# A change to a kernel

A Trainium2 kernel in raw Bass. Each change is traced through the code before it is run; then its result is given, and at the end why.

## The inputs

From the reference program:

~~~python
kernel_name = 'mk_metaformer_d2_conv_nchw512_r4_996d38'
~~~

The reference program's inputs, by name, type and shape:

~~~text
x: float32 [2, 128, 16, 16]
L0_conv_norm_w: float32 [128]
L0_conv_norm_b: float32 [128]
L0_conv_in_proj_w: float32 [512, 128]
L0_conv_conv_w: float32 [256, 1, 4]
L0_conv_conv_b: float32 [256]
L0_conv_x_proj_w: float32 [40, 256]
L0_conv_dt_proj_w: float32 [256, 8]
L0_conv_dt_proj_b: float32 [256]
L0_conv_A_log: float32 [256, 16]
L0_conv_D: float32 [256]
L0_conv_out_proj_w: float32 [128, 256]
L0_ffn_gate_w: float32 [128, 8]
L0_ffn_w1: float32 [8, 128, 512]
L0_ffn_b1: float32 [8, 512]
L0_ffn_w2: float32 [8, 512, 128]
L0_ffn_b2: float32 [8, 128]
L0_ffn_ln_g: float32 [128]
L0_ffn_ln_b: float32 [128]
L1_conv_A: float32 [16]
L1_ffn_W_gate: float32 [128, 16]
L1_ffn_W1: float32 [16, 128, 256]
L1_ffn_W2: float32 [16, 256, 128]
~~~

## The kernel

This version passes the check below. Parts that the changes do not touch are left out, as marked.

~~~python
from contextlib import ExitStack
import numpy as np
import concourse.bass as bass
from concourse import mybir
F32 = mybir.dt.float32
F32R = mybir.dt.float32r
BF16 = mybir.dt.bfloat16
ALU = mybir.AluOpType
ACT = mybir.ActivationFunctionType
AX = mybir.AxisListType
NB = 2
C = 128
H = 16
T = 256
TT = T // 128
DI = 256
DC = DI // 128
NS = 16
TAPS = 4
DTR = 8
BC = 2 * NS
SPLIT = 3
XP = SPLIT * BC + DTR
DT0 = SPLIT * BC
EXPERTS = (8, 16)
# ... lines 26 to 30 left out
RING = 2
PAIR = 2
NP = NS // PAIR
PASSES = 2 * NB
ACC = TT * UNITS
COLS = {}
_at = 0
for _name, _width in (("in_w", 2 * DI), ("out_w", DC * C), ("xproj", DC * (DTR + BC)), ("conv_b", DC), ("conv_w", DC * TAPS),
                      ("a_log", DC * NS), ("d_skip", DC), ("norm_w", 1), ("norm_b", 1), ("ln_g", 1),
                      ("ln_b", 1), ("gate0", EXPERTS[0]), ("gate1", EXPERTS[1]), ("b1", UNITS * UC)):
    COLS[_name] = (_at, _at + _width)
    _at += _width
PACKED = _at
SEMS = """
x_loaded params_loaded rows_loaded decay_loaded b2_loaded w1_0_loaded w2_0_loaded w1_1_loaded w2_1_loaded
# ... lines 46 to 54 stand in the diff
out_ps out_sb out_stored
""".split()
def bass_metaformer(nc, x, packed, dt_rows, w1_0, w2_0, b2, decay, w1_1, w2_1, out):
    with ExitStack() as ctx:
        def sb(name, shape, dt=F32):
            return ctx.enter_context(nc.sbuf_tensor(name, shape, dt))
        def per_batch(name, shape, dt=F32):
            return [sb(f"{name}_{b}", shape, dt) for b in range(NB)]
# ... lines 63 to 72 left out
        sel_id = sb("sel_id", [SPLIT * BC, BC], BF16)
        sel = sb("sel", [SPLIT * BC, BC * 128], BF16)
        neg_half = sb("neg_half", [128, 1])
        xproj_w = sb("xproj_w", [128, DC, XP])
        outw_half = sb("outw_half", [128, DC * C])
        a_neg = sb("a_neg", [128, DC * NS])
        diag_d = sb("diag_d", [128, DC, 128])
        x_tok = sb("x_tok", [128, NB * TT, C])
        xs_a = sb("xs_a", [128, NB * TT, C])
        xs_b = sb("xs_b", [128, NB * TT, C])
        xs = sb("xs", [C, NB, T])
        u2 = sb("u2", [128, DC, NB, T])
        th_u = sb("th_u", [128, DC, NB, T])
# ... lines 86 to 91 stand in the diff
        dtr = sb("dtr", [128, NB, T])
        dt_e = th_u
        dt_l = u2
        dt_w = sz2
        dt = sb("dt", [128, DC, NB, T])
        dtx = per_batch("dtx", [128, DC, T])
        da = [sb(f"da_{p}", [128, PAIR, DC, T]) for p in range(RING)]
# ... lines 99 to 102 left out
        yz = dtx
        stats = per_batch("stats", [128, TT, 6])
        mv = per_batch("mv", [128, TT, 2])
        veps = per_batch("veps", [128, TT])
        rstd = per_batch("rstd", [128, TT])
        rstd_b = per_batch("rstd_b", [128, TT])
        norm_a = per_batch("norm_a", [128, TT, C])
        norm_b = per_batch("norm_b", [128, TT, C])
        t_tok = per_batch("t_tok", [128, TT, C])
        xn_tok = per_batch("xn_tok", [128, TT, C])
        xg_tok = per_batch("xg_tok", [128, TT, C])
        x_full = per_batch("x_full", [C, T])
        x_hi = per_batch("x_hi", [C, T], F32R)
        x_lo = per_batch("x_lo", [C, T], F32R)
        mx = per_batch("mx", [128, TT])
        z_sub = [[sb(f"z_sub_{l}_{b}", [128, TT, EXPERTS[l]]) for b in range(NB)] for l in range(2)]
# ... lines 119 to 123 left out
        top2 = per_batch("top2", [128, TT, 8])
# ... lines 125 to 131 left out
        acc = [sb(f"acc_{k}", [128, TT, C]) for k in range(2 * NB)]
# ... lines 133 to 135 left out
        b_ps, h_ps, o_ps = banks("b_ps", RING), banks("h_ps", RING), banks("o_ps", RING)
# ... lines 137 to 139 left out
        y_sum = [a.rearrange("p (c t) -> p c t", c=DC) for a in y_bank]
        xt_ps = xin_ps = [b_ps[:, 0, :], b_ps[:, 1, :]]
        xs_ps = z_ps = [h_ps[:, 0, :], h_ps[:, 1, :]]
        xd_ps = [o_ps[:, 0, :], m_ps]
        dt_ps = [o_ps[:, 1, :], y_ps]
        def halves(bank):
            return bank.rearrange("p (c t) -> p c t", c=DC)
# ... lines 147 to 157 stand in the diff
            singles = min(len(groups) + len(groups) % RING, end)
            for k in range(singles):
                plan.append((*work, k, k + 1))
                plan += [(name, layer, b) for name in (groups[k] if k < len(groups) else [])]
            return plan + ([(*work, singles, end)] if singles < end else [])
# ... lines 163 to 170 stand in the diff
        plan += between(("experts", 0, 0), UNITS, in_experts, 0, 1)[1:]
        plan += between(("experts", 0, 1), UNITS, mixer, 1, 0)
        plan += between(("experts", 1, 0), UNITS, mixer, 1, 1)
        plan += between(("experts", 1, 1), UNITS, [["store_t"], ["store"]], 1, 0)
        plan += [("store_t", 1, 1), ("store", 1, 1)]
        @block.sync
        def _(sp):
            sp.dma_start(x_cm[:], x).then_inc(s["x_loaded"], 16)
            sp.dma_start(par[:], packed).then_inc(s["params_loaded"], 16)
            sp.dma_start(dtw[DT0:DT0 + DTR + 1, :], dt_rows).then_inc(s["rows_loaded"], 16)
# ... lines 181 to 194 left out
                sp.wait_ge(s["out_sb"], b + 1)
                sp.dma_start(out[:, b, :], out_sb[b][:]).then_inc(s["out_stored"], 16)
            sp.wait_ge(s["out_stored"], 16 * NB)
        @block.gpsimd
        def _(pool):
            chain = [0]
            def link(ins):
# ... lines 202 to 210 stand in the diff
                                    pattern=[[-1, 128]], channel_multiplier=1).then_inc(s["ident_ready"], 1)
            link(nc.gpsimd.memset(neg_half[:], -0.5))
            link(nc.gpsimd.memset(sel_id[:], 0.0))
            for j in range(SPLIT):
                link(nc.gpsimd.affine_select(out=sel_id[:], in_=sel_id[:], compare_op=ALU.not_equal, fill=1.0,
                                             base=-BC * j, pattern=[[-1, BC]], channel_multiplier=1))
            link(nc.gpsimd.memset(dtr[DT0:DT0 + 32, :, :], 1.0))
            for b in range(NB):
                link(nc.gpsimd.memset(da[b][:, :, :, 0:1], 0.0))
                link(nc.gpsimd.memset(top2[b][:], -1.0))
                for layer in range(2):
                    link(nc.gpsimd.memset(prob[layer][b][:], -1.0))
            def constants_2():
                pool.wait_ge(s["params_loaded"], 16)
                link(nc.gpsimd.tensor_scalar(outw_half[:], col("out_w"), 0.5, None, ALU.mult))
                pool.sem_inc(s["outw_ready"], 1)
                pool.wait_ge(s["a_exp"], 1)
                nc.gpsimd.tensor_scalar(a_neg[:], a_neg[:], -1.0, None, ALU.mult).then_inc(s["a_ready"], 1)
                nc.gpsimd.tensor_scalar(sel[:].rearrange("k (n m) -> k n m", m=128),
                                        sel_id[:].rearrange("k (n o) -> k n o", o=1).to_broadcast([SPLIT * BC, BC, 128]),
                                        1.0, None, ALU.mult).then_inc(s["sel_ready"], 1)
            def scan(b, k0, k1):
                def pair(k, p):
                    m = k + NP * b
                    pool.wait_ge(s["h_done"], m + (1 + RING))
                    pool.wait_ge(s["cb_done"], m + (1 + RING))
                    pool.wait_ge(s["y_done"], m + 1)
                    nc.gpsimd.tensor_tensor(hc[p][:], hs[p][:],
                                            cb[p][:].rearrange("p i (o t) -> p i o t", o=1).to_broadcast([128, PAIR, DC, T]),
                                            ALU.mult).then_inc(s["hc_done"], 1)
                repeat(pool, k0, k1, pair)
            def low_part(k, u, p):
                layer = k // NB
                pool.wait_ge(s[f"w1_{layer}_loaded"], 32)
                pool.wait_ge(s["w1_hi_done"], u + (UNITS * k + 1))
                nc.gpsimd.tensor_tensor(w1_lo[p][:], w1[layer][:, bass.ds(u * UW, UW)], w1_hi[p][:].bitcast(F32),
                                        ALU.subtract).then_inc(s["w1_staged"], 1)
            def experts(layer, b, u0, u1):
                k = NB * layer + b
                end = min(u1, UNITS - RING)
                if u0 < end:
                    repeat(pool, u0 + RING, end + RING, lambda u, p: low_part(k, u, p))
# ... lines 253 to 280 stand in the diff
            def link(ins):
                chain[0] += 1
                ins.then_inc(s["act_chain"], 1)
                act.wait_ge(s["act_chain"], chain[0])
            act.sem_inc(s["cb_done"], RING)
            act.sem_inc(s["gelu_done"], RING)
            def constants():
                act.wait_ge(s["params_loaded"], 16)
                nc.scalar.activation(a_neg[:], col("a_log"), ACT.Exp).then_inc(s["a_exp"], 1)
            def conv(b):
                act.wait_ge(s["xin_ps"], b + 1)
                taps = col("conv_w").rearrange("p (c k) -> p c k", c=DC)
                for c in range(DC):
                    nc.scalar.activation(u2[:, c, b, :], halves(xin_ps[b])[:, c, :], ACT.Identity,
                                         scale=taps[:, c, TAPS - 1:TAPS], bias=col("conv_b")[:, c:c + 1]).then_inc(s["tap_ready"], 1)
            def silu(b):
                act.wait_ge(s["u_ready"], DC * (b + 1))
                nc.scalar.activation(th_u[:, :, b, :], u2[:, :, b, :], ACT.Tanh, scale=0.5).then_inc(s["th_u"], 1)
                act.wait_ge(s["z_ps"], b + 1)
                nc.scalar.activation(th_z[:, :, b, :], halves(z_ps[b]), ACT.Tanh, scale=0.5).then_inc(s["th_z"], 1)
            def x_proj(b):
                act.wait_ge(s["xdbl_ps"], b + 1)
                nc.scalar.activation(dtr[DT0:XP, b, :], xd_ps[b][DT0:XP, 0:T], ACT.Copy).then_inc(s["dtr_ready"], 1)
                nc.scalar.activation(parts[:, b, :], xd_ps[b][0:SPLIT * BC, 0:T], ACT.Copy).then_inc(s["high_ready"], 1)
                if b == NB - 1:
                    for u in range(RING):
                        high_part(0, u, u)
            def softplus(b):
                act.wait_ge(s["dt_ps"], b + 1)
                link(nc.scalar.activation(dt_w[:, :, b, :], halves(dt_ps[b]), ACT.Abs))
                nc.scalar.activation(dt_e[:, :, b, :], dt_w[:, :, b, :], ACT.Exp, scale=-1.0).then_inc(s["exp_dt"], 1)
# ... lines 312 to 317 stand in the diff
                    act.wait_ge(s["h_done"], m + 1)
                    for i in range(PAIR):
                        for c in range(DC):
                            ins = nc.scalar.activation(da[p][:, i, c, 1:T], dt[:, c, b, 1:T], ACT.Exp,
                                                       scale=a_neg[:, bass.ds(k * PAIR + (c * NS + i), 1)])
                    ins.then_inc(s["da_done"], 1)
                    act.wait_ge(s["bc_ready"], m + 1)
                    act.wait_ge(s["hc_done"], m + 1)
                    nc.scalar.activation(cb[p][:], bc_ps[p][1].rearrange("p (i t) -> p i t", i=PAIR),
                                         ACT.Copy).then_inc(s["cb_done"], 1)
                if k0 == 0:
                    act.wait_ge(s["a_ready"], 1)
                    act.wait_ge(s["dt_ready"], b + 1)
                repeat(act, k0, k1, pair)
            def expert_in(layer, b):
                k = NB * layer + b
                act.wait_ge(s["xn_ps"], k + 1)
                if layer == 0:
                    ins = nc.scalar.activation(x_full[b][:], m_ps[:, 0:T], ACT.Identity, scale=col("ln_g"), bias=col("ln_b"))
                else:
                    ins = nc.scalar.activation(x_full[b][:], m_ps[:, 0:T], ACT.Copy)
                ins.then_inc(s["x_full"], 1)
                act.wait_ge(s["x_full"], k + 1)
                nc.scalar.activation(x_hi[b][:], x_full[b][:], ACT.Copy).then_inc(s["x_hi_ready"], 1)
            def softmax(layer, b):
                act.wait_ge(s["z_sub"], NB * layer + b + 1)
                nc.scalar.activation(z_exp[layer][b][:], z_sub[layer][b][:], ACT.Tanh, scale=0.25).then_inc(s["z_tanh"], 1)
            def high_part(k, u, p):
                layer = k // NB
                act.wait_ge(s[f"w1_{layer}_loaded"], 32)
                nc.scalar.activation(w1_hi[p][:], w1[layer][:, bass.ds(u * UW, UW)], ACT.Copy).then_inc(s["w1_hi_done"], 1)
            def gelu(k, u, p):
                act.wait_ge(s["h_ready"], u + (UNITS * k + 1 + RING))
                act.wait_ge(s["w2_done"], u + (UNITS * k + 1))
                if k < NB:
                    for c in range(UC):
                        at = COLS["b1"][0] + c
                        ins = nc.scalar.activation(hid[p][:, c, :], h_ps[:, p, T * c:T * (c + 1)], ACT.Gelu,
                                                   bias=par[:, bass.ds(u * UC + at, 1)])
# ... lines 357 to 371 left out
            does = {"constants": constants, "conv": conv, "silu": silu, "x_proj": x_proj, "softplus": softplus, "log": log, "scan": scan, "expert_in": expert_in, "softmax": softmax, "experts": experts}
            for step, *arg in plan:
                if step in does:
                    does[step](*arg)
        @block.vector
        def _(dve):
            chain = [0]
            def link(ins):
                chain[0] += 1
                ins.then_inc(s["dve_chain"], 1)
                dve.wait_ge(s["dve_chain"], chain[0])
# ... lines 383 to 398 stand in the diff
                    ins = nc.vector.tensor_scalar(dst[:, t, :], src[:, t, :], mv[:, t, 0:1], root[:, t:t + 1],
                                                  ALU.subtract, ALU.mult)
                return ins
            def clamp(dst, src):
                return nc.vector.tensor_scalar(dst, src, CLAMP, -CLAMP, ALU.min, ALU.max)
# ... lines 404 to 411 stand in the diff
                    ins = nc.vector.tensor_scalar(diag_d[:, c, :], ident[:], col("d_skip")[:, c:c + 1], 0.5, ALU.mult, ALU.mult)
                ins.then_inc(s["diag_ready"], 1)
                dve.wait_ge(s["decay_loaded"], 16)
                link(nc.vector.tensor_scalar(decay_sb[:], decay_sb[:], 1e-6, None, ALU.max))
            def x_stats(b):
# ... lines 417 to 428 stand in the diff
            def in_proj(b):
                dve.wait_ge(s["xs_ps"], b + 1)
                link(nc.vector.tensor_scalar(xs[:, b, :], xs_ps[b][:, 0:T], col("norm_w"), col("norm_b"), ALU.mult, ALU.add))
                clamp(xs[:, b, :], xs[:, b, :]).then_inc(s["xs_ready"], 1)
            def conv(b):
                taps = col("conv_w").rearrange("p (c k) -> p c k", c=DC)
                last = [0] * DC
                dve.wait_ge(s["tap_ready"], DC * (b + 1))
                for back in range(1, TAPS):
                    for c in range(DC):
                        if back > 1:
                            dve.wait_ge(s["dve_chain"], last[c])
                        ins = nc.vector.scalar_tensor_tensor(u2[:, c, b, back:T], halves(xin_ps[b])[:, c, 0:T - back],
                                                             taps[:, c, TAPS - 1 - back:TAPS - back],
                                                             u2[:, c, b, back:T], ALU.mult, ALU.add)
                        if back < TAPS - 1:
                            chain[0] += 1
                            last[c] = chain[0]
                            ins.then_inc(s["dve_chain"], 1)
                        else:
                            ins.then_inc(s["u_ready"], 1)
            def silu(b):
                dve.wait_ge(s["u_ready"], DC * (b + 1))
# ... lines 452 to 461 stand in the diff
                link(nc.vector.tensor_tensor(rest[:, b, :], rows[0:n], parts[:, b, :], ALU.subtract))
                nc.vector.tensor_copy(parts[BC:2 * BC, b, :], rest[BC:2 * BC, b, :])
                link(nc.vector.tensor_copy(mid[2 * BC:n, b, :], rest[2 * BC:n, b, :]))
                nc.vector.tensor_tensor(parts[2 * BC:n, b, :], rest[2 * BC:n, b, :], mid[2 * BC:n, b, :],
                                        ALU.subtract).then_inc(s["parts_ready"], 1)
            def softplus(b):
                w, e = dt_w[:, :, b, :], dt_e[:, :, b, :]
# ... lines 469 to 485 stand in the diff
                    nc.vector.tensor_tensor(dbx[p][:], dtx[b][:].rearrange("p (o c) t -> p o c t", o=1).to_broadcast([128, PAIR, DC, T]),
                                            rows.to_broadcast([128, PAIR, DC, T]), ALU.mult).then_inc(s["dbx_done"], 1)
                def states(k, p):
                    m = k + NP * b
                    dve.wait_ge(s["dbx_done"], m + (1 + RING))
                    dve.wait_ge(s["da_done"], m + 1)
                    dve.wait_ge(s["hc_done"], m + 1)
                    flat = (a[p][:].rearrange("p i c t -> p (i c t)") for a in (hs, da, dbx))
                    nc.vector.tensor_tensor_scan(*flat, 0.0, ALU.mult, ALU.add).then_inc(s["h_done"], 1)
# ... lines 495 to 497 left out
                if b == 0 and k0 == 0:
                    inputs(0, 0, 0)
                repeat(dve, k0, min(k1, NP - 1), pair)
                if k1 == NP:
                    if b + 1 < NB:
                        inputs(b + 1, 0, 0)
# ... lines 504 to 538 stand in the diff
                dve.wait_ge(s["logit_ps"], NB * layer + b + 1)
                link(nc.vector.tensor_reduce(out=mx[b][:], in_=logits, op=ALU.max, axis=AX.X))
                nc.vector.tensor_tensor(z_sub[layer][b][:], logits,
                                        mx[b][:].rearrange("p (t o) -> p t o", o=1).to_broadcast(wide),
                                        ALU.subtract).then_inc(s["z_sub"], 1)
            def softmax(layer, b):
                n = EXPERTS[layer]
                th, den, root = z_exp[layer][b], z_den[layer][b], z_sub[layer][b]
                dve.wait_ge(s["z_tanh"], NB * layer + b + 1)
                link(nc.vector.tensor_scalar(den[:], th[:], -1.0, 1.0, ALU.mult, ALU.add))
                link(nc.vector.reciprocal(den[:], den[:]))
                link(nc.vector.scalar_tensor_tensor(root[:], th[:], 1.0, den[:], ALU.add, ALU.mult))
                link(nc.vector.tensor_tensor(th[:], root[:], root[:], ALU.mult))
                link(nc.vector.tensor_reduce(out=zsum[b][:], in_=th[:], op=ALU.add, axis=AX.X))
                link(nc.vector.reciprocal(zsum[b][:], zsum[b][:]))
                link(nc.vector.tensor_tensor(prob[layer][b][:, :, 0:n], th[:],
                                             zsum[b][:].rearrange("p (t o) -> p t o", o=1).to_broadcast([128, TT, n]), ALU.mult))
            def gates(layer, b):
# ... lines 557 to 561 left out
                link(nc.vector.tensor_copy(top2[b][:, :, 0:TOPK], top8[b][:, :, 0:TOPK]))
                for t in range(TT):
                    ins = nc.vector.match_replace(out=rest_p[:, t, :], in_to_replace=top2[b][:, t, :],
                                                  in_values=pr[:, t, :], imm_value=0.0)
                link(ins)
                if layer == 0:
                    link(nc.vector.tensor_tensor(comb8[b][:], pr[:, :, 0:n], rest_p[:, :, 0:n], ALU.subtract))
                    nc.vector.tensor_copy(comb[0][b][:].rearrange("p t (e o) -> p t e o", o=UNITS // n),
                                          comb8[b][:].rearrange("p t (e o) -> p t e o", o=1).to_broadcast([128, TT, n, UNITS // n])
                                          ).then_inc(s["comb_ready"], 1)
                else:
                    nc.vector.tensor_tensor(comb[1][b][:], pr[:, :, 0:n], rest_p[:, :, 0:n], ALU.subtract).then_inc(s["comb_ready"], 1)
            def gates_tc(layer, b):
                dve.wait_ge(s["comb_ps"], b + 1)
# ... lines 576 to 581 stand in the diff
                def unit(u, p):
                    dve.wait_ge(s["w2_done"], u + (UNITS * k + 1 + RING))
                    for t in range(TT):
                        dve.wait_ge(s["acc_done"], u * TT + (ACC * k + TT + t + 1))
                        nc.vector.scalar_tensor_tensor(acc[k][:, t, :], o_ps[:, p, 128 * t:128 * (t + 1)],
                                                       comb[layer][b][:, t, bass.ds(u, 1)], acc[k][:, t, :],
                                                       ALU.mult, ALU.add).then_inc(s["acc_done"], 1)
                first, end = max(u0 - 1, 0), (u1 if u1 == UNITS else u1 - 1)
                if first == 0 and end > 0:
                    dve.wait_ge(s["comb_ready"], k + 1)
                    dve.wait_ge(s["acc_started"], k + 1)
# ... lines 593 to 599 stand in the diff
                    ins = nc.vector.tensor_tensor_scan(norm_b[b][:, t, :], decay_sb[:, t:t + 1].to_broadcast([128, C]),
                                                       norm_a[b][:, t, :], 0.0, ALU.mult, ALU.add)
                link(ins)
            def mix_add(layer, b):
# ... lines 604 to 617 stand in the diff
                if step in does:
                    does[step](*arg)
                if (step, *arg) == ("x_stats", NB - 1):
                    constants()
        @block.tensor
        def _(pe):
            pe.sem_inc(s["h_ready"], RING)
            pe.sem_inc(s["w2_done"], RING)
            pe.sem_inc(s["y_done"], RING)
            def to_channels(dst, src):
                for t in range(TT):
                    ins = nc.tensor.transpose(dst[:, 128 * t:128 * (t + 1)], src[:, t, :], ident[:])
                return ins
            def to_tokens(dst, src):
                for t in range(TT):
                    ins = nc.tensor.transpose(dst[:, t, :], src[:, 128 * t:128 * (t + 1)], ident[:])
                return ins
            def keep_warm(sem, value, n=3):
                pe.wait_ge(s[sem], value)
                for _ in range(n):
                    nc.tensor.matmul(m_ps[:, 0:128], ident[:], ident[:], start=True, stop=True)
            def x_stats(b):
                if b == 0:
                    keep_warm("ident_ready", 1)
# ... lines 642 to 644 left out
            def inner_x(b):
                if b == 0:
                    for sem, value in (("var1", 1), ("var1", 2), ("rstd1", 2), ("var2", 1), ("var2", 2)):
                        keep_warm(sem, value)
                pe.wait_ge(s["xs_tok"], b + 1)
                to_channels(xs_ps[b][:, 0:T], xs_b[:, TT * b:TT * (b + 1), :]).then_inc(s["xs_ps"], 1)
            def in_proj(b):
                pe.wait_ge(s["xs_ready"], b + 1)
                for bank, done in ((0, "xin_ps"), (1, "z_ps")):
                    for c in range(DC):
                        ins = nc.tensor.matmul((xin_ps, z_ps)[bank][b][:, T * c:T * (c + 1)],
                                               col("in_w")[:, DI * bank + 128 * c:DI * bank + 128 * (c + 1)], xs[:, b, :],
                                               start=True, stop=True)
                    ins.then_inc(s[done], 1)
            def silu(b):
                if b == 0:
                    keep_warm("tap_ready", DC * NB, 6)
                pe.wait_ge(s["xproj_ready"], 1)
                pe.wait_ge(s["xc_ready"], b + 1)
                for c in range(DC):
                    ins = nc.tensor.matmul(xd_ps[b][0:XP, 0:T], xproj_w[:, c, :], xc2[:, c, b, :], start=(c == 0), stop=(c == DC - 1))
                ins.then_inc(s["xdbl_ps"], 1)
            def x_proj(b):
                pe.wait_ge(s["rows_loaded"], 16)
                pe.wait_ge(s["dtr_ready"], b + 1)
                for c in range(DC):
                    ins = nc.tensor.matmul(dt_ps[b][:, T * c:T * (c + 1)], dtw[DT0:XP + 1, 128 * c:128 * (c + 1)],
                                           dtr[DT0:XP + 1, b, :], start=True, stop=True)
                ins.then_inc(s["dt_ps"], 1)
            def spread(b, k, p):
                m = k + NP * b
                pe.wait_ge(s["dbx_done"], m + 1)
                pe.wait_ge(s["cb_done"], m + 1)
                for which in range(2):
                    for i in range(PAIR):
                        ins = nc.tensor.matmul(bc_ps[p][which][:, T * i:T * (i + 1)],
                                               sel[:, bass.ds((k * PAIR + (i + NS * which)) * 128, 128)], parts[:, b, :],
                                               start=True, stop=True)
                ins.then_inc(s["bc_ready"], 1)
            def add(b, k, p, last=False):
                pe.wait_ge(s["hc_done"], k + (NP * b + 1 + RING))
# ... lines 686 to 688 left out
            def scan(b, k0, k1):
                def pair(k, p):
                    add(b, k + (-RING), p)
                    spread(b, k + RING, p)
                if b == 0 and k0 == 0:
                    for sem, value in (("parts_ready", NB), ("exp_dt", 1), ("onep_dt", NB), ("ln_dt", 1), ("ln_dt", NB)):
                        keep_warm(sem, value)
                    pe.wait_ge(s["sel_ready"], 1)
                    pe.wait_ge(s["parts_ready"], 1)
                    pe.wait_ge(s["dt_ready"], 1)
                    for k in range(RING):
                        spread(0, k, k)
                    pe.wait_ge(s["diag_ready"], 1)
# ... lines 702 to 709 stand in the diff
                            pe.wait_ge(s["dt_ready"], NB)
                        for c in range(DC):
                            nc.tensor.matmul(y_sum[b][:, c, :], diag_d[:, c, :], xc2[:, c, b, :], start=(c == 0), stop=False)
                    spread(b, k + RING, k)
                first, end = max(k0, RING), min(k1, NP - RING)
                if first < end:
                    repeat(pe, first, end, pair)
                for k in range(max(k0, NP - RING), k1):
                    add(b, k - RING, k % RING)
                    if b + 1 < NB:
                        spread(b + 1, k + RING - NP, k % RING)
            def last_sums():
                for k in range(NP - RING, NP):
                    add(NB - 1, k, k % RING, last=(k == NP - 1))
            def out_proj(layer, b):
                pe.wait_ge(s["outw_ready"], 1)
                pe.wait_ge(s["yz_ready"], b + 1)
# ... lines 727 to 730 left out
                ins.then_inc(s["o_ps"], 1)
            def to_channel(layer, b):
                pe.wait_ge(s["xn_tok"], NB * layer + b + 1)
                to_channels(m_ps[:, 0:T], xg_tok[b]).then_inc(s["xn_ps"], 1)
            def logits(layer, b):
                n = EXPERTS[layer]
                pe.wait_ge(s["x_full"], NB * layer + b + 1)
                for t in range(TT):
                    ins = nc.tensor.matmul(m_ps[:, n * t:n * (t + 1)], x_full[b][:, 128 * t:128 * (t + 1)], col(f"gate{layer}"),
                                           start=True, stop=True)
                ins.then_inc(s["logit_ps"], 1)
            def gates_t(layer, b):
                pe.wait_ge(s["comb_ready"], b + 1)
# ... lines 744 to 746 left out
            def bias2(layer, b):
# ... lines 748 to 752 left out
            def experts(layer, b, u0, u1):
                k = NB * layer + b
                def hidden(u, p):
                    pe.wait_ge(s["w1_staged"], u + (UNITS * k + 1))
                    pe.wait_ge(s["gelu_done"], u + (UNITS * k + 1))
                    for c in range(UC):
                        at = slice(128 * c, 128 * (c + 1))
                        nc.tensor.matmul(h_ps[:, p, T * c:T * (c + 1)], w1_hi[p][:, at], x_hi[b][:], start=True, stop=False)
                        nc.tensor.matmul(h_ps[:, p, T * c:T * (c + 1)], w1_hi[p][:, at], x_lo[b][:], start=False, stop=False)
                        ins = nc.tensor.matmul(h_ps[:, p, T * c:T * (c + 1)], w1_lo[p][:, at], x_hi[b][:], start=False, stop=True)
                    ins.then_inc(s["h_ready"], 1)
                def output(u, p):
                    pe.wait_ge(s["gelu_done"], u + (UNITS * k + 1 + RING))
                    pe.wait_ge(s["acc_done"], u * TT + (ACC * k + TT))
                    for t in range(TT):
                        for c in range(UC):
                            ins = nc.tensor.matmul(o_ps[:, p, 128 * t:128 * (t + 1)], hid[p][:, c, 128 * t:128 * (t + 1)],
# ... lines 770 to 774 left out
                if u0 == 0:
                    pe.wait_ge(s["xsplit"], k + 1)
# ... lines 777 to 788 left out
            def store_t(layer, b):
                pe.wait_ge(s["acc_done"], ACC * (NB + b + 1) + RING * TT)
                to_channels(m_ps[:, 0:T], acc[NB + b]).then_inc(s["out_ps"], 1)
            does = {"x_stats": x_stats, "inner_x": inner_x, "in_proj": in_proj, "silu": silu, "x_proj": x_proj, "scan": scan, "last_sums": last_sums, "out_proj": out_proj, "to_channel": to_channel,
                    "logits": logits, "gates_t": gates_t, "bias2": bias2, "experts": experts, "store_t": store_t}
            for step, *arg in plan:
                if step in does:
                    does[step](*arg)
# ... lines 797 to 808 left out
def kernel(x, L0_conv_norm_w, L0_conv_norm_b, L0_conv_in_proj_w, L0_conv_conv_w, L0_conv_conv_b, L0_conv_x_proj_w,
# ... lines 810 to 814 left out
    def chunks(a):
        a = np.asarray(a).reshape(-1, 128, np.asarray(a).size // np.asarray(a).shape[0])
# ... lines 817 to 834 left out
    ap = {name: nc.dram_tensor(name, a.shape, mybir.dt.from_np(a.dtype), kind="ExternalInput").ap()
# ... lines 836 to 842 left out
~~~

## The check

Each version is built for the chip and then run in the instruction-level simulator with its race detector on. The run must end, and the outputs must be finite and agree with the reference within bounds. A version can fail by a data race, a semaphore race, a deadlock, NaN or inf, wrong values, a read of memory that it has not written, or a refusal by the build. The simulator fills memory that was never written with NaN and refuses most reads of bytes that still belong to an earlier tile.

## Change 1, to the kernel above

~~~diff
--- before.py
+++ after.py
@@ -46,9 +46,9 @@
 ident_ready sel_ready xproj_ready outw_ready a_exp a_ready diag_ready
 pool_chain dve_chain act_chain
 xt_ps var1 rstd1 var2 rstd2 xs_tok xs_ps xs_ready xin_ps z_ps tap_ready u_ready th_u th_z xc_ready sz_ready
-xdbl_ps dtr_ready high_ready parts_ready dt_ps exp_dt onep_dt ln_dt dt_ready
+xdbl_ps dtr_ready high_ready parts_ready dt_ps exp_dt onep_dt rounding_dt ln_dt log1p_ready dt_ready dtx_ready z_copied
 bc_ready dbx_done cb_done da_done h_done hc_done y_done
-yz_ready o_ps var3 rstd3 var4 rstd4 var5 rstd5 xn_tok xn_ps x_full x_hi_ready xsplit logit_ps z_sub z_tanh comb_ready
+yz_ready o_ps var3 rstd3 var4 rstd4 xn_ready t_ready rstd5 xn_tok xn_ps x_full x_hi_ready xsplit logit_ps z_sub z_tanh comb_ready
 comb_ps combT_ready b2_ps
 w1_hi_done w1_staged h_ready gelu_done w2_done acc_started acc_done
 var6 rstd6 var7 rstd7
@@ -86,6 +86,7 @@
         th_z = sb("th_z", [128, DC, NB, T])
         xc2 = sb("xc2", [128, DC, NB, T])
         sz2 = sb("sz2", [128, DC, NB, T])
+        zc = sb("zc", [128, DC, NB, T])
         rest = xs_a[0:SPLIT * BC].rearrange("p (b t) c -> p b (t c)", b=NB)
         mid = sb("mid", [SPLIT * BC, NB, T], BF16)
         parts = sb("parts", [SPLIT * BC, NB, T], BF16)
@@ -147,11 +148,11 @@
         bc_ps = [(b_ps[:, p, :], o_ps[:, p, :]) for p in range(RING)]
         s = {name: ctx.enter_context(nc.semaphore(name)) for name in SEMS}
         block = ctx.enter_context(nc.Block())
-        in_scan = [[], ["gate_out"], ["out_proj", "out_norm", "root_3"], ["skip_norm", "root_4"], ["inner_norm", "root_5"],
+        in_scan = [[], ["gate_out"], ["out_proj", "out_norm", "root_3"], ["skip_norm", "root_4"], ["inner_norm"],
                    ["inner_scale"], ["to_channel", "expert_in"], ["logits", "logit_max"]]
         routed = [["to_channel"], ["expert_in"], ["logits", "logit_max"], ["softmax"], ["top2"]]
         in_experts = [[], ["gate_out"], ["out_proj", "out_norm"], ["root_3", "skip_norm"], ["root_4", "inner_norm"],
-                      ["root_5", "inner_scale"]] + routed + [["gates_t", "gates_tc"], ["bias2", "start_sum"]]
+                      ["inner_scale"]] + routed + [["gates_t", "gates_tc"], ["bias2", "start_sum"]]
         mixer = [["mix_stats"], ["root_6", "mix_norm"], ["mix_add"], ["root_7", "inner_scale"]] + routed
         def between(work, end, groups, layer, b):
             plan = []
@@ -163,8 +164,7 @@
         plan = [("constants",)]
         for stage in ("x_stats", "x_norm", "inner_x", "in_proj", "conv", "silu", "x_proj", "softplus", "log"):
             plan += [(stage, b) for b in range(NB)]
-        plan += [("step_size", 0), ("scan", 0, 0, 2), ("step_size", 1), ("scan", 0, 2, 4), ("gate", 0), ("gate", 1),
-                 ("scan", 0, 4, NP)]
+        plan += [("step_size", 0), ("step_size", 1), ("gate", 0), ("scan", 0, 0, RING), ("gate", 1), ("scan", 0, RING, NP)]
         plan += between(("scan", 1), NP, in_scan, 0, 0)
         plan += [("softmax", 0, 0), ("top2", 0, 0), ("experts", 0, 0, 0, 1),
                  ("last_sums",), ("gates_t", 0, 0), ("gates_tc", 0, 0), ("bias2", 0, 0), ("start_sum", 0, 0)]
@@ -202,9 +202,9 @@
                 chain[0] += 1
                 ins.then_inc(s["pool_chain"], 1)
                 pool.wait_ge(s["pool_chain"], chain[0])
-            def rsqrt(dst, var, var_sem, done, k):
-                pool.wait_ge(s[var_sem], k + 1)
-                nc.gpsimd.tensor_tensor(dst, var, neg_half[:, 0:1].to_broadcast(list(var.shape)), ALU.pow).then_inc(s[done], 1)
+            def rsqrt(dst, var, eps, done):
+                link(nc.gpsimd.tensor_scalar(dst, var, eps, None, ALU.add))
+                nc.gpsimd.tensor_tensor(dst, dst, neg_half[:, 0:1].to_broadcast(list(dst.shape)), ALU.pow).then_inc(s[done], 1)
             pool.sem_inc(s["hc_done"], RING)
             link(nc.gpsimd.memset(ident[:], 0.0))
             nc.gpsimd.affine_select(out=ident[:], in_=ident[:], compare_op=ALU.not_equal, fill=1.0, base=0,
@@ -253,28 +253,59 @@
                 for u in range(max(u0, end), u1):
                     if k + 1 < PASSES:
                         low_part(k + 1, u + RING - UNITS, u % RING)
-            roots = {"root_3": "3", "root_4": "4", "root_6": "6", "root_7": "7"}
+            def step_size(b):
+                if b == 0:
+                    return
+                e, ln = dt_e[:, :, b, :], dt_l[:, :, b, :]
+                pool.wait_ge(s["rounding_dt"], b + 1)
+                pool.wait_ge(s["ln_dt"], b + 1)
+                nc.gpsimd.tensor_tensor(ln, ln, e, ALU.subtract).then_inc(s["log1p_ready"], 1)
+                pool.wait_ge(s["dt_ready"], b + 1)
+                nc.gpsimd.tensor_tensor(dtx[b][:], xc2[:, :, b, :], dt[:, :, b, :], ALU.mult).then_inc(s["dtx_ready"], 1)
+            def gate(b):
+                pool.wait_ge(s["th_z"], b + 1)
+                link(nc.gpsimd.tensor_scalar(th_z[:, :, b, :], th_z[:, :, b, :], 1.0, None, ALU.add))
+                pool.wait_ge(s["z_copied"], b + 1)
+                pool.wait_ge(s["rounding_dt"], b + 1)
+                nc.gpsimd.tensor_tensor(sz2[:, :, b, :], th_z[:, :, b, :], zc[:, :, b, :], ALU.mult).then_inc(s["sz_ready"], 1)
+            def root_4(layer, b):
+                link(nc.gpsimd.tensor_tensor(veps[b][:], rstd[b][:], rstd[b][:], ALU.mult))
+                link(nc.gpsimd.tensor_tensor(veps[b][:], veps[b][:], mv[b][:, :, 1], ALU.mult))
+                rsqrt(rstd_b[b][:], veps[b][:], 1e-5, "rstd5")
+            def inner_scale(layer, b):
+                pool.wait_ge(s["xn_ready"], b + 1)
+                nc.gpsimd.tensor_tensor(t_tok[b][:], t_tok[b][:], xn_tok[b][:], ALU.add).then_inc(s["t_ready"], 1)
+            def expert_in(layer, b):
+                pool.wait_ge(s["x_hi_ready"], NB * layer + b + 1)
+                nc.gpsimd.tensor_tensor(x_lo[b][:], x_full[b][:], x_hi[b][:].bitcast(F32), ALU.subtract).then_inc(s["xsplit"], 1)
+            roots = {"x_stats": ("1", 1e-6), "x_norm": ("2", 1e-5), "root_3": ("3", 1e-5), "root_4": ("4", 1e-5),
+                     "root_6": ("6", 1e-6), "root_7": ("7", 1e-5)}
             for step, *arg in plan:
-                if step == "x_stats":
-                    rsqrt(rstd[arg[0]][:], veps[arg[0]][:], "var1", "rstd1", arg[0])
-                elif step == "x_norm":
-                    rsqrt(rstd_b[arg[0]][:], veps[arg[0]][:], "var2", "rstd2", arg[0])
-                    if arg[0] == NB - 1:
+                if step in roots:
+                    b = arg[-1]
+                    which, eps = roots[step]
+                    pool.wait_ge(s["var" + which], b + 1)
+                    rsqrt((rstd_b if which == "2" else rstd)[b][:], mv[b][:, :, 1], eps, "rstd" + which)
+                    if step == "root_4":
+                        pool.wait_ge(s["rstd4"], b + 1)
+                        root_4(*arg)
+                    if (step, b) == ("x_norm", NB - 1):
                         constants_2()
-                elif step == "log":
-                    if arg[0] == NB - 1:
-                        for u in range(RING):
-                            low_part(0, u, u)
+                elif (step, *arg) == ("log", NB - 1):
+                    for u in range(RING):
+                        low_part(0, u, u)
+                elif step == "step_size":
+                    step_size(*arg)
+                elif step == "gate":
+                    gate(*arg)
+                elif step == "inner_scale" and arg[0] == 0:
+                    inner_scale(*arg)
+                elif step == "expert_in":
+                    expert_in(*arg)
                 elif step == "scan":
                     scan(*arg)
                 elif step == "experts":
                     experts(*arg)
-                elif step in roots:
-                    b = arg[1]
-                    rsqrt(rstd[b][:], veps[b][:], "var" + roots[step], "rstd" + roots[step], b)
-                elif step == "root_5":
-                    b = arg[1]
-                    rsqrt(rstd_b[b][:], veps[b][:], "var5", "rstd5", b)
         @block.scalar
         def _(act):
             chain = [0]
@@ -312,6 +343,9 @@
             def log(b):
                 act.wait_ge(s["onep_dt"], b + 1)
                 nc.scalar.activation(dt_l[:, :, b, :], dt_w[:, :, b, :], ACT.Ln).then_inc(s["ln_dt"], 1)
+                if b == NB - 1:
+                    for i in range(NB):
+                        nc.scalar.activation(zc[:, :, i, :], halves(z_ps[i]), ACT.Copy).then_inc(s["z_copied"], 1)
             def scan(b, k0, k1):
                 def pair(k, p):
                     m = k + NP * b
@@ -383,16 +417,15 @@
             dve.sem_inc(s["dbx_done"], RING)
             dve.sem_inc(s["h_done"], RING)
             dve.sem_inc(s["acc_done"], RING * TT)
-            def statistics(n, src, stats, mv, veps, eps, done):
+            def statistics(n, src, stats, mv, done):
                 for t in range(n):
                     ins = nc.vector.bn_stats(stats[:, t, :], src[:, t, :])
                 link(ins)
                 for t in range(n):
                     ins = nc.vector.bn_aggr(mv[:, t, :], stats[:, t, :])
-                link(ins)
-                nc.vector.tensor_scalar(veps[:], mv[:, :, 1], eps, None, ALU.add).then_inc(s[done], 1)
-            def batch_statistics(b, src, eps, done):
-                statistics(TT, src, stats[b], mv[b], veps[b], eps, done)
+                ins.then_inc(s[done], 1)
+            def batch_statistics(b, src, done):
+                statistics(TT, src, stats[b], mv[b], done)
             def normalise(n, dst, src, mv, root, root_sem, k):
                 dve.wait_ge(s[root_sem], k + 1)
                 for t in range(n):
@@ -404,8 +437,10 @@
             def constants():
                 dve.wait_ge(s["params_loaded"], 16)
                 wx = col("xproj").rearrange("p (c r) -> p c r", c=DC)
-                for j in range(SPLIT):
-                    nc.vector.tensor_scalar(xproj_w[:, :, BC * j:BC * (j + 1)], wx[:, :, DTR:DTR + BC], 0.5, None, ALU.mult)
+                copies = xproj_w[:, :, 0:DT0].rearrange("p c (j r) -> p c j r", j=SPLIT)
+                for at, half in ((slice(0, NS), 0.25), (slice(NS, BC), 0.5)):
+                    rows = wx[:, :, DTR + at.start:DTR + at.stop].rearrange("p c (o r) -> p c o r", o=1)
+                    nc.vector.tensor_scalar(copies[:, :, :, at], rows.to_broadcast([128, DC, SPLIT, NS]), half, None, ALU.mult)
                 nc.vector.tensor_scalar(xproj_w[:, :, DT0:XP], wx[:, :, 0:DTR], 0.5, None, ALU.mult).then_inc(s["xproj_ready"], 1)
                 dve.wait_ge(s["ident_ready"], 1)
                 for c in range(DC):
@@ -417,12 +452,12 @@
                 at = slice(TT * b, TT * (b + 1))
                 dve.wait_ge(s["xt_ps"], b + 1)
                 link(nc.vector.tensor_copy(x_tok[:, at, :], xt_ps[b][:, 0:T].rearrange("p (t c) -> p t c", t=TT)))
-                batch_statistics(b, x_tok[:, at, :], 1e-6, "var1")
+                batch_statistics(b, x_tok[:, at, :], "var1")
             def x_norm(b):
                 at = slice(TT * b, TT * (b + 1))
                 link(normalise(TT, xs_a[:, at, :], x_tok[:, at, :], mv[b], rstd[b], "rstd1", b))
                 link(clamp(xs_a[:, at, :], xs_a[:, at, :]))
-                batch_statistics(b, xs_a[:, at, :], 1e-5, "var2")
+                batch_statistics(b, xs_a[:, at, :], "var2")
             def inner_x(b):
                 at = slice(TT * b, TT * (b + 1))
                 normalise(TT, xs_b[:, at, :], xs_a[:, at, :], mv[b], rstd_b[b], "rstd2", b).then_inc(s["xs_tok"], 1)
@@ -452,10 +487,6 @@
                 dve.wait_ge(s["th_u"], b + 1)
                 nc.vector.scalar_tensor_tensor(xc2[:, :, b, :], th_u[:, :, b, :], 1.0, u2[:, :, b, :],
                                                ALU.add, ALU.mult).then_inc(s["xc_ready"], 1)
-            def gate(b):
-                dve.wait_ge(s["th_z"], b + 1)
-                nc.vector.scalar_tensor_tensor(sz2[:, :, b, :], th_z[:, :, b, :], 1.0, halves(z_ps[b]),
-                                               ALU.add, ALU.mult).then_inc(s["sz_ready"], 1)
             def x_proj(b):
                 rows, n = xd_ps[b][:, 0:T], SPLIT * BC
                 dve.wait_ge(s["high_ready"], b + 1)
@@ -469,17 +500,22 @@
                 dve.wait_ge(s["exp_dt"], b + 1)
                 nc.vector.tensor_scalar(w, e, 1.0, None, ALU.add).then_inc(s["onep_dt"], 1)
                 dve.wait_ge(s["onep_dt"], b + 1)
-                link(nc.vector.scalar_tensor_tensor(e, w, -1.0, e, ALU.add, ALU.subtract))
+                nc.vector.scalar_tensor_tensor(e, w, -1.0, e, ALU.add, ALU.subtract).then_inc(s["rounding_dt"], 1)
             def step_size(b):
                 e, ln = dt_e[:, :, b, :], dt_l[:, :, b, :]
-                dve.wait_ge(s["ln_dt"], b + 1)
-                link(nc.vector.tensor_tensor(ln, ln, e, ALU.subtract))
+                if b == 0:
+                    dve.wait_ge(s["rounding_dt"], 1)
+                    dve.wait_ge(s["ln_dt"], 1)
+                    nc.vector.tensor_tensor(ln, ln, e, ALU.subtract).then_inc(s["log1p_ready"], 1)
+                dve.wait_ge(s["log1p_ready"], b + 1)
                 nc.vector.scalar_tensor_tensor(dt[:, :, b, :], halves(dt_ps[b]), 0.0, ln, ALU.max, ALU.add).then_inc(s["dt_ready"], 1)
-                dve.wait_ge(s["dt_ready"], b + 1)
-                link(nc.vector.scalar_tensor_tensor(dtx[b][:], xc2[:, :, b, :], 0.5, dt[:, :, b, :], ALU.mult, ALU.mult))
+                if b == 0:
+                    dve.wait_ge(s["dt_ready"], 1)
+                    nc.vector.tensor_tensor(dtx[b][:], xc2[:, :, b, :], dt[:, :, b, :], ALU.mult).then_inc(s["dtx_ready"], 1)
             def scan(b, k0, k1):
                 def inputs(b, k, p):
                     m = k + NP * b
+                    dve.wait_ge(s["dtx_ready"], b + 1)
                     dve.wait_ge(s["h_done"], m + 1)
                     dve.wait_ge(s["bc_ready"], m + 1)
                     rows = bc_ps[p][0].rearrange("p (i o t) -> p i o t", i=PAIR, o=1)
@@ -504,35 +540,28 @@
                     states(NP - 1, (NP - 1) % RING)
             def gate_out(layer, b):
                 dve.wait_ge(s["y_done"], NP * (b + 1) + RING)
-                dve.wait_ge(s["sz_ready"], NB)
+                dve.wait_ge(s["sz_ready"], b + 1)
                 nc.vector.tensor_tensor(yz[b][:], y_sum[b], sz2[:, :, b, :], ALU.mult).then_inc(s["yz_ready"], 1)
             def out_norm(layer, b):
                 dve.wait_ge(s["o_ps"], b + 1)
                 link(clamp(norm_a[b][:], m_tok))
-                batch_statistics(b, norm_a[b], 1e-5, "var3")
+                batch_statistics(b, norm_a[b], "var3")
             def skip_norm(layer, b):
                 link(normalise(TT, norm_b[b], norm_a[b], mv[b], rstd[b], "rstd3", b))
                 link(clamp(norm_b[b][:], norm_b[b][:]))
                 link(nc.vector.tensor_tensor(t_tok[b][:], x_tok[:, TT * b:TT * (b + 1), :], norm_b[b][:], ALU.add))
-                batch_statistics(b, t_tok[b], 1e-5, "var4")
+                batch_statistics(b, t_tok[b], "var4")
             def inner_norm(layer, b):
-                link(normalise(TT, xn_tok[b], t_tok[b], mv[b], rstd[b], "rstd4", b))
-                link(nc.vector.tensor_tensor(veps[b][:], rstd[b][:], rstd[b][:], ALU.mult))
-                link(nc.vector.tensor_tensor(veps[b][:], veps[b][:], mv[b][:, :, 1], ALU.mult))
-                nc.vector.tensor_scalar(veps[b][:], veps[b][:], 1e-5, None, ALU.add).then_inc(s["var5"], 1)
-                link(nc.vector.tensor_tensor(t_tok[b][:], t_tok[b][:], xn_tok[b][:], ALU.add))
+                normalise(TT, xn_tok[b], t_tok[b], mv[b], rstd[b], "rstd4", b).then_inc(s["xn_ready"], 1)
             def inner_scale(layer, b):
                 if layer == 0:
+                    dve.wait_ge(s["xn_ready"], b + 1)
                     dve.wait_ge(s["rstd5"], b + 1)
                     for t in range(TT):
                         ins = nc.vector.tensor_scalar(xg_tok[b][:, t, :], xn_tok[b][:, t, :], rstd_b[b][:, t:t + 1], None, ALU.mult)
                 else:
                     ins = normalise(TT, xg_tok[b], acc[NB + b], mv[b], rstd[b], "rstd7", b)
                 ins.then_inc(s["xn_tok"], 1)
-            def expert_in(layer, b):
-                k = NB * layer + b
-                dve.wait_ge(s["x_hi_ready"], k + 1)
-                nc.vector.tensor_tensor(x_lo[b][:], x_full[b][:], x_hi[b][:].bitcast(F32), ALU.subtract).then_inc(s["xsplit"], 1)
             def logit_max(layer, b):
                 wide = [128, TT, EXPERTS[layer]]
                 logits = m_ps[:, 0:TT * EXPERTS[layer]].rearrange("p (t e) -> p t e", t=TT)
@@ -576,6 +605,7 @@
                 nc.vector.tensor_copy(combT[b][:], m_ps[0:EXPERTS[0], 0:T]).then_inc(s["combT_ready"], 1)
             def start_sum(layer, b):
                 dve.wait_ge(s["b2_ps"], b + 1)
+                dve.wait_ge(s["t_ready"], b + 1)
                 nc.vector.tensor_tensor(acc[b][:], t_tok[b][:], m_tok, ALU.add).then_inc(s["acc_started"], 1)
             def experts(layer, b, u0, u1):
                 k = NB * layer + b
@@ -593,7 +623,7 @@
                 repeat(dve, first, end, unit)
             def mix_stats(layer, b):
                 dve.wait_ge(s["acc_done"], ACC * (b + 1) + RING * TT)
-                batch_statistics(b, acc[b], 1e-6, "var6")
+                batch_statistics(b, acc[b], "var6")
             def mix_norm(layer, b):
                 link(normalise(TT, norm_a[b], acc[b], mv[b], rstd[b], "rstd6", b))
                 for t in range(TT):
@@ -604,14 +634,14 @@
                 k = NB + b
                 nc.vector.tensor_tensor(acc[k][:], acc[b][:], norm_b[b][:], ALU.add).then_inc(s["acc_started"], 1)
                 dve.wait_ge(s["acc_started"], k + 1)
-                batch_statistics(b, acc[k], 1e-5, "var7")
+                batch_statistics(b, acc[k], "var7")
             def store(layer, b):
                 dve.wait_ge(s["out_ps"], b + 1)
                 nc.vector.tensor_copy(out_sb[b][:], m_ps[:, 0:T]).then_inc(s["out_sb"], 1)
             does = {"x_stats": x_stats, "x_norm": x_norm, "inner_x": inner_x, "in_proj": in_proj, "conv": conv,
-                    "silu": silu, "x_proj": x_proj, "softplus": softplus, "step_size": step_size, "gate": gate, "scan": scan, "gate_out": gate_out,
+                    "silu": silu, "x_proj": x_proj, "softplus": softplus, "step_size": step_size, "scan": scan, "gate_out": gate_out,
                     "out_norm": out_norm, "skip_norm": skip_norm, "inner_norm": inner_norm, "inner_scale": inner_scale,
-                    "expert_in": expert_in, "logit_max": logit_max, "softmax": softmax, "top2": gates,
+                    "logit_max": logit_max, "softmax": softmax, "top2": gates,
                     "gates_tc": gates_tc, "start_sum": start_sum, "experts": experts, "mix_stats": mix_stats,
                     "mix_norm": mix_norm, "mix_add": mix_add, "store": store}
             for step, *arg in plan:
@@ -702,8 +732,6 @@
                 for k in range(k0, min(k1, RING)):
                     if b:
                         add(b - 1, NP - RING + k, k, last=(k == RING - 1))
-                    if b == 0:
-                        keep_warm("cb_done", k + 1 + RING)
                     if k == RING - 1:
                         pe.wait_ge(s["parts_ready"], NB)
                         if b:
~~~

### Trace

1. Hunks in order.
- SEMS: adds rounding_dt, log1p_ready, dtx_ready, z_copied, xn_ready, t_ready; drops var5.
- Buffer `zc` [128, 2, 2, 256] fp32, 4 KiB per partition.
- Plan: root_5 leaves; both step_size steps precede the scan; gate(0), scan 0..2, gate(1), scan 2..8.
- Pool: rsqrt adds eps itself and reads `mv`; new step_size, gate, root_4, inner_scale, expert_in.
- Act: `log(1)` also copies z_ps[0..1] to zc.
- Vector: statistics lose the eps add; xproj_w gets 0.25 for the B rows; gate and expert_in removed; rounding_dt increment; step_size split by b; inputs wait on dtx_ready; gate_out waits `sz_ready` b+1; inner_norm shortened; start_sum waits t_ready.
- PE: one keep_warm removed.

2. Space. zc adds 4096 bytes per partition. Many allocations are in omitted lines, so no total can be formed; this stays unjudged.

3. Statistics and roots. `bn_aggr(mv...)` raises var1; Pool waits `var1` b+1, links `dst = mv + eps`, then raises dst to -0.5 in place. The next writer of `mv[b]` is the var2 statistics, issued after normalise waited `rstd1`. The Pool add reading mv finished before the pow because of `link`. The same chain holds for 3, 4 and 7. root_4 additionally reads `mv[b][:, :, 1]` after rstd4; Vector waits `rstd5` in inner_scale before mix_stats rewrites mv. All closed. The Pool operands are SBUF only: mv, rstd, rstd_b, veps, neg_half.

4. root_4 arithmetic: veps = rstd² · var, +1e-5, power -0.5 into rstd_b, raising rstd5. The old code computed the same on Vector plus root_5. Before this, Pool waits `rstd4`, so its own write is visible. rstd_b's last reader, inner_x, precedes var3 on Vector. Closed.

5. xproj_w. wx has 8 + 32 columns; columns 8..24 are B, 24..40 are C. `copies` is [128, 2, 3, 32] from 96 columns. B gets 0.25 and C 0.5. xc2 holds 2·silu, so 0.5 restores x for C, and the extra 0.5 on B replaces the 0.5 dropped from dtx. The product dtx·B is unchanged. The final tensor_scalar raises xproj_ready after the two others on the same queue, and the Trainium skill calls the Vector queue strict FIFO. Closed.

6. sz2 and dt_w share bytes. Does Pool gate(0) overwrite dt_w while Act takes its log? Pool step_size(1) comes earlier in the plan and waits `ln_dt` 2 and `rounding_dt` 2, so both readers of both halves have finished. `th_z` b+1 covers the Act write and `z_copied` b+1 the zc write. The `+1` on th_z is linked before the product. Pool reads zc, never the PSUM bank. Closed.

7. z_ps is h_ps. Act reads it during log(1). The next writer is PE `hidden`, behind `xsplit` 1, which Pool raises after `x_hi_ready`, raised by Act after the zc copies. Act is strict FIFO. Closed. The old sz_ready dependence is not needed for that bank.

8. Pool x_lo. It waits `x_hi_ready` k+1, which Act raised after x_full. For layer 1 the old x_lo readers are done, since mix_stats waited acc_done up to ACC·(b+1)+4 before xn_tok. Closed.

9. t_tok. Pool adds xn_tok after `xn_ready` b+1, which also follows the reads by statistics and normalise. Vector start_sum waits `t_ready` b+1. inner_scale reads xn_tok and only shares reads with Pool. Closed.

10. Deadlock order. For step_size(1): Pool needs ln_dt 2 and rounding_dt 2, both from earlier plan steps; Vector then needs log1p_ready 2; Pool then needs dt_ready 2; Vector inputs need dtx_ready 1 for b = 0. No cycle. gate(1) on Pool needs only finished items. PE's `dt_ready` NB wait is met before the diagonal matmul into y_ps.

11. log1p_ready counts. Vector for b = 0:
`nc.vector.tensor_tensor(ln, ln, e, ALU.subtract).then_inc(s["log1p_ready"], 1)`, then `dve.wait_ge(s["log1p_ready"], b + 1)`, value 1. Pool for b = 1:
`nc.gpsimd.tensor_tensor(ln, ln, e, ALU.subtract).then_inc(s["log1p_ready"], 1)`.
The semaphore starts at 0 and has no initial sem_inc. Which increment gives 1?

12. Is Pool's increment ordered after Vector's? Pool step_size(0) returns at once. Pool step_size(1) waits `rounding_dt` 2, raised by Vector in softplus(1), and `ln_dt` 2, raised by Act in log(1). Vector runs softplus(0), softplus(1), then step_size(0). Both of Pool's waits are therefore met by events that do not follow Vector's subtract of b = 0. Pool's earlier low_part calls wait only w1 loads and w1_hi_done. No path runs from Vector's first log1p increment to Pool's.

13. Effect. If Pool's subtract of half b = 1 finishes first, log1p_ready is 1 while Vector's subtract of half b = 0 is in flight. Vector's wait for 1 passes, and `dt[:, :, 0, :]` is computed from ln in bytes not yet surely landed. The Trainium skill's VectorE page states that the pipeline drain does not make a same-engine read-after-write safe and that the semaphore removes the stale read. So the wait guards a real hazard and can be met by the wrong increment. Typical timing favours Vector, since Pool needs the later Ln and is slower, but that is not an order.

14. dtx_ready, the same shape: Vector raises for b = 0, Pool for b = 1. Pool's increment follows `dt_ready` 2, raised by Vector's dt(1), issued behind dtx(0) on the strict FIFO queue. The first increment is thus Vector's. This one closes where log1p_ready does not. sz_ready, t_ready, xsplit and z_copied each have one incrementing engine.

15. Removed keep_warm("cb_done") wrote only m_ps. spread keeps its own `cb_done` m+1 and `dbx_done` m+1 waits, and bc_ps reuse still rests on those. gate_out with `sz_ready` b+1 matches Pool's order gate(0), gate(1). Closed.

16. Ranking: the single defect found in the printed lines is the wait for log1p_ready 1, which unordered Vector and Pool increments can satisfy. It occurs before the scan starts and is visible to an order-based check whatever the timing. The data hazard on ln(0) is its consequence, so the semaphore race is the expected report. The untotalled SBUF growth is the lesser doubt.

Verdict before the run: it fails with a semaphore race (chance of passing: 12 in 100).

### Result

The version failed with a semaphore race.

~~~text
SemaphoreRace: DVE (I-1273) waits for semaphore $144 log1p_ready >= 1, which can be met by DVE (I-1271) (incremented it to 1) and also by Pool (I-143) (incremented it to 2): on hardware the wait may pass after either.
~~~

## Trying a fix

Steps 11 to 13 found this: DVE I-1271 raises log1p_ready to 1 for half 0, Pool I-143 raises it for half 1, and DVE I-1273 waits for 1. Pool's increment must follow Vector's; dtx_ready already has that order through dt_ready.

~~~diff
--- before.py
+++ after.py
@@ -260,4 +260,5 @@
                 pool.wait_ge(s["rounding_dt"], b + 1)
                 pool.wait_ge(s["ln_dt"], b + 1)
+                pool.wait_ge(s["log1p_ready"], b)
                 nc.gpsimd.tensor_tensor(ln, ln, e, ALU.subtract).then_inc(s["log1p_ready"], 1)
                 pool.wait_ge(s["dt_ready"], b + 1)
~~~

Pool now waits for log1p_ready 1 before its subtract, so its increment follows the one that the Vector wait counted, and the final count stays 2. No cycle arises, since Vector's first subtract needs only rounding_dt 1 and ln_dt 1. No space is added. The remaining risk is a later fault hidden by this early report, among the reassigned Pool steps, or numeric or left-out lines; the printed orders for those look closed. Chance of passing: 84 in 100.

The patched version passed the check.

The run confirms that Pool's wait for `log1p_ready` at 1 closes the reported race and that no deadlock or wrong value follows in the simulator; the patched version was not run on a chip. The patch cures the fault. It makes Pool's half 1 subtract wait for Vector's half 0 subtract. A separate semaphore for Vector's subtract would also mend it.

## Why change 1 failed

The rule that decides the case: for a wait for at least a count, an increment that it did not count is safe when it is ordered after the wait, or after the increments that the wait counted. The message shows an increment ordered after neither.

Before the change, Vector did both subtracts under `link`, so each was awaited on its own `dve_chain` and no other engine could meet that wait.

A chip can be harmed if Pool's increment comes first: the wait then passes before Vector's `ln` has surely landed. The Trainium skill's VectorE page measures stale same-engine reads where no semaphore separates the two instructions. Step 13 expects the other order from typical timing, but no printed run measures it on a chip.

The trace in hindsight. Step 12 decided it, by finding no path from Vector's first increment to Pool's; step 11 gives the wait value, and step 13 the early pass of the wait that the message reports as possible. The message says nothing of step 13's stale `ln`. The result closes step 2's space doubt, since the version was built and ran with the 4096 bytes of `zc`. Step 14 closed `dtx_ready` by inferring completion order from the Vector queue's FIFO issue. The patched version still shares that semaphore between Vector and Pool, and it passed, so the check accepts that order. Step 10's absence of a cycle was reasoned, and the passing run agrees for the patched version, with Pool's added wait.

To carry over. When per-batch work is split between two engines but keeps one counting semaphore, check for each wait that every increment it does not count is ordered after the wait, or after the increments that it counts. Otherwise add one of those orders, or give each producer its own semaphore.
